# A change to a kernel

A Trainium2 kernel in raw Bass. Each change is traced through the code before it is run; then its result is given, and at the end why.

## The inputs

From the reference program:

~~~python
kernel_name = 'mk_recurrent_d1_jaxref_r8_0f5f28'
~~~

The reference program's inputs, by name, type and shape:

~~~text
L0_attn_hidden_states: float32 [2, 1024, 512]
L0_attn_Wqkv: float32 [1536, 512]
L0_attn_q_ln_w: float32 [512]
L0_attn_q_ln_b: float32 [512]
L0_attn_k_ln_w: float32 [512]
L0_attn_k_ln_b: float32 [512]
L0_attn_Wout: float32 [512, 512]
L0_ffn_gate_w: int32 [512, 1792]
L0_ffn_gate_z: int32 [4, 1792]
L0_ffn_gate_s: float32 [4, 1792]
L0_ffn_up_w: int32 [512, 1792]
L0_ffn_up_z: int32 [4, 1792]
L0_ffn_up_s: float32 [4, 1792]
L0_ffn_down_w: int32 [1792, 512]
L0_ffn_down_z: int32 [14, 512]
L0_ffn_down_s: float32 [14, 512]
~~~

## The kernel

This version passes the check below. Parts that the changes do not touch are left out, as marked.

~~~python
from contextlib import ExitStack
import concourse.bass as bass
from concourse import mybir
F32 = mybir.dt.float32
F32R = mybir.dt.float32r
BF16 = mybir.dt.bfloat16
I32 = mybir.dt.int32
ALU = mybir.AluOpType
ACT = mybir.ActivationFunctionType
AX = mybir.AxisListType
P = 128
BATCH, SEQ, D = 2, 1024, 512
HEADS, HD = 32, 16
INNER = 1792
TOK = BATCH * SEQ
TILES = TOK // P
KT = D // P
IT = INNER // P
GH = 4
GROUPS = HEADS // GH
NG = BATCH * GROUPS
QT = SEQ // P
VW = HD + 1
# ... lines 24 to 28 left out
SCALE = HD ** -0.5
ROWS_MAX = 108
ROWS = 111
# ... lines 32 to 37 stand in the diff
        def sem(name):
            return ctx.enter_context(nc.semaphore(name))
        def sb_in(c):
            return lambda name, shape, dt: c.enter_context(nc.sbuf_tensor(name, shape, dt))
        sb = sb_in(ctx)
        bank = [ctx.enter_context(nc.psum_tensor(f"bank{n}", [P, 512], F32)) for n in range(4)]
        pair = [ctx.enter_context(nc.psum_tensor(f"pair{n}", [P, 2, 512], F32)) for n in range(2)]
        wo_hi = sb("wo_hi", [P, KT, D], F32R)
        wo_lo = sb("wo_lo", [P, KT, D], F32R)
        ident = sb("ident", [P, P], F32)
        identb = sb("identb", [P, P], BF16)
# ... lines 49 to 57 stand in the diff
        def as_slot(t, **sizes):
            flat = t[:, :, :].rearrange("p k s -> p (k s)").bitcast(BF16)
# ... lines 60 to 66 stand in the diff
            raw_out = sa("raw_out", [P, KT, D], F32)
            wq_hi = sa("wq_hi", [P, KT, 3 * D], F32R)
            wq_lo = sa("wq_lo", [P, KT, 3 * D], F32R)
            lnb = sa("lnb", [P, 4, D], F32)
# ... lines 71 to 81 left out
            mvq = sa("mvq", [P, 2, 2], F32)
            vex = sa("vex", [P, 3], F32)
# ... lines 84 to 90 stand in the diff
            ks.append(sbb("ks1", [P, GH, SEQ], BF16))
# ... lines 92 to 105 stand in the diff
            xc_lo = sc("xc_lo", [P, KT, 512], F32R)
            ws_hi = [sc(f"ws_hi{n}", [P, 3, 512], F32R) for n in range(2)]
            ws_lo = [sc(f"ws_lo{n}", [P, 3, 512], F32R) for n in range(2)]
            h_hi = [sc(f"h_hi{n}", [P, 512], F32R) for n in range(2)]
# ... lines 110 to 115 stand in the diff
        stk_in = [[sem(f"stk_in{n}_{b}") for b in range(2)] for n in range(2)]
        LOADS = (16 * 15, 16 * 14)
        def load(sp, i, s, b):
            cols = slice(b * 512, (b + 1) * 512)
            p0 = (i % 2) * 64
            for r, both in enumerate(((0, 0), (1, 0), (2, 0), (0, 1), (1, 1), (0, 2))):
                rows = slice(r * HD, (r + 1) * HD)
                src = stk[:, bass.ds(i // GROUPS, 1), bass.ds(p0, 64), bass.ds((i % GROUPS) // 2, 1), :, :]
                for a, dst in enumerate((qs[s][rows, b, :, :], ks[s][rows, :, cols])):
                    part = src[a].rearrange("a (j c) k w s -> w c (a j) (k s)", j=GH)[both[a]]
                    sp.dma_start(dst, part[:, :, cols]).then_inc(stk_in[s][b], 16)
            g = i % GROUPS
            sp.dma_start(qs[s][96:ROWS_MAX, b, :, :], qrows[bass.ds(g, 1), :, :, cols].rearrange("a p j s -> (a p) j s"))\
              .then_inc(stk_in[s][b], 16)
            sp.dma_start(ks[s][96:ROWS, :, cols], krows[bass.ds(g, 1), :, :, cols].rearrange("a p j s -> (a p) j s"))\
              .then_inc(stk_in[s][b], 16)
# ... lines 132 to 165 stand in the diff
        parts_of_plan = (spread(LATE[HEAD:], 0, OWN_END), spread(EARLY[:LATER_KEYS], OWN_END - 1, LOW_AT),
# ... lines 167 to 175 stand in the diff
        HEAD_ORDER = EARLY + LATE[:HEAD]
        PREP = len(HEAD_ORDER)
        number = ({x: n for n, x in enumerate(order)}, {x: n for n, x in enumerate(own)})
        def at(x, last):
            return number[last is True][x]
        def ring_bank(x, last):
            return b_m[(PREP + at(x, last)) % 3]
# ... lines 183 to 207 stand in the diff
        setup_done = sem("setup_done")
        whi_done, wlo_done = sem("whi_done"), sem("wlo_done")
        x_stat, x_mv, x_var, x_rstd, xn_done = sem("x_stat"), sem("x_mv"), sem("x_var"), sem("x_rstd"), sem("xn_done")
        xt_ps, xhi_done, xlo_done = sem("xt_ps"), sem("xhi_done"), sem("xlo_done")
        proj_v, proj_q, proj_k = sem("proj_v"), sem("proj_q"), sem("proj_k")
        v_copy, v_clip, v_out = sem("v_copy"), sem("v_clip"), [sem(f"v_out{u}") for u in range(2)]
        qk_clip, qk_stat, qk_mv, qk_mid = sem("qk_clip"), sem("qk_stat"), sem("qk_mv"), sem("qk_mid")
        qk_var, qk_rstd, qk_ln = sem("qk_var"), sem("qk_rstd"), sem("qk_ln")
# ... lines 216 to 232 left out
        with nc.Block() as block:
            @block.sync
            def _(sp):
# ... lines 236 to 244 left out
                def body(c, s, q, first, last):
                    if last:
                        for n in range(2):
                            sp.wait_ge(v_out[n], 8 * QT)
                            sp.wait_ge(part_out[n], 8 * QT)
                        for b in (1, 0):
                            load(sp, 0, 0, b)
                    for u in range(2):
                        t = 2 * c + u
                        if not last:
# ... lines 255 to 261 stand in the diff
                        sp.dma_start(vscr[t // QT, t % QT], vst[:, u, :, :].rearrange("p (g h) w -> p g (h w)", g=GROUPS))\
                          .then_inc(v_out[u], 16)
# ... lines 264 to 375 left out
            def _(dve):
# ... lines 377 to 444 left out
                def body(c, s, q, first, last):
                    for u in range(2):
# ... lines 447 to 473 left out
                        aggr(t, 0)
                        if prev:
# ... lines 476 to 486 stand in the diff
                for a in range(2):
                    rescale(t, a)
                for n in range(FILL_A, FILL_B):
                    take(dve, EARLY[n], b_m[n % 3], n)
                for a in range(2):
# ... lines 492 to 498 stand in the diff
                    pe.wait_ge(xn_done, t + 1)
                    if not (isinstance(t, int) and t < 1):
                        pe.wait_ge(xlo_done, t)
                    for kt in range(KT):
                        mm = pe.transpose(b_xt[:, kt * P:(kt + 1) * P], xn[:, kt * P:(kt + 1) * P], ident[:, :])
                    mm.then_inc(xt_ps, 1)
# ... lines 505 to 534 left out
                            qk_trans(t - 1)
                        project(t, u, 1, b_k, proj_k, (qk_clip, 2 * t))
# ... lines 537 to 542 stand in the diff
                    if n < 3:
# ... lines 544 to 546 left out
                    score(pe, 0, pc, b_m[n % 3], n)
# ... lines 548 to 567 stand in the diff
                    body(2 * ip + s, s, ip, None)
            for s in range(2):
                body(NG - 2 + s, s, NG // 2 - 1, s == 1)
        with nc.Block() as block:
            @block.sync
            def _(sp):
                def half_job(jj):
                    if not (isinstance(jj, int) and jj == 0):
                        sp.wait_ge(z_mul, jj)
                    sp.dma_start(zst[:, :].bitcast(I32), z_all[bass.ds(jj, 1), :].to_broadcast([P, HALF])).then_inc(z_in, 16)
# ... lines 578 to 584 stand in the diff
                def body(i, s, ip, last):
# ... lines 586 to 589 left out
                    else:
# ... lines 591 to 620 stand in the diff
                    pool.wait_ge(z_conv, jj + 1)
                    apart(pool, "pool")
                    pool.tensor_tensor(w, w, zst[:, :], ALU.subtract).then_inc(z_sub, 1)
# ... lines 624 to 640 stand in the diff
            @block.scalar
            def _(act):
                def send_d(s, b, done):
                    act.dma_start(qs[s][ROWS_MAX:ROWS, b, :, :].rearrange("a j (t c) -> a (j t) c", c=P), dt_sb[b][:, :])\
                       .then_inc(done, 16)
                def send_d1(s, count, n):
                    act.wait_ge(s_full[0], count)
                    act.activation(dt_sb[1][:, :], pair[0][0:48, 0, 0:P // 2].bitcast(BF16), ACT.Copy).then_inc(d_copied, 1)
                    act.wait_ge(d_copied, n)
                    send_d(s, 1, d1_in)
                def exps(i, e, p, last):
# ... lines 652 to 654 left out
                    act.activation(pr[e % 3][:, 2 * p:2 * p + 2, 0:w], pair[p][:, :, 0:w], ACT.Exp, scale=SCALE)\
# ... lines 656 to 661 stand in the diff
                    act.wait_ge(z_in, 48 * jj + 48)
# ... lines 663 to 682 left out
                        convert(3 * ip + 1)
# ... lines 684 to 714 stand in the diff
                def body(i, s, ip, last):
                    for h in range(PLACES):
                        ring(i, plan[h], last)
# ... lines 718 to 720 left out
            def _(pe):
                def ring(i, s, work, last=None):
# ... lines 723 to 738 stand in the diff
                def slot0_free(i, e, last):
                    if e == D1_AT + 1 and not last:
# ... lines 741 to 743 left out
                def second(i, s, e, p):
# ... lines 745 to 752 left out
                    mm.then_inc(s_full[p], 1)
                def pv(i, s, e):
                    qb, kt, c0 = STEPS[e]
                    pe.wait_ge(exp_done, 2 * NSTEP * i + 2 * e + 2)
                    if kt == 0:
                        pe.wait_ge(ot_done, EXTRA + 2 * i + 1 - qb)
                    for j in range(GH):
                        mm = pe.matmul(b_o[32 * j:32 * j + VW, c0:512], vs[s][:, kt, j * VW:(j + 1) * VW],
# ... lines 761 to 776 stand in the diff
                            pe.wait_ge(d1_in, 16 * i + 16)
# ... lines 778 to 800 left out
        def w_cols(n, it):
            rows = w_f[:, n * KT * INNER:(n + 1) * KT * INNER].rearrange("p (k c) -> p k c", k=KT)
# ... lines 803 to 809 stand in the diff
            sem("gu_done"), sem("silu_done"), sem("h_mul"), sem("hh_done"), sem("hl_done"), sem("down_done"))
        y_sum, y_silu, y_mul, y_add = sem("y_sum"), sem("y_silu"), sem("y_mul"), sem("y_add")
# ... lines 812 to 818 stand in the diff
            body(NB - 1, True)
        with nc.Block() as block:
            @block.sync
            def _(sp):
                def slot_used(b, u):
# ... lines 824 to 829 stand in the diff
                    if not last:
# ... lines 831 to 833 left out
                    for u in range(4):
                        if last:
                            sp.wait_ge(*((y_add, u // 2 + 1) if u % 2 else (xuse_p, C_P + 4 * b + u // 2 + 1)))
                        else:
                            sp.wait_ge(xuse_p, C_P + 4 * b + u + 1)
                        sp.dma_start(out_t[4 * b + u], s_sb[:, u, :]).then_inc(o_stored[u], 16)
                blocks(sp, body)
                for n in range(4):
# ... lines 842 to 848 stand in the diff
                    return pool.tensor_tensor(dst, src, hi.bitcast(F32), ALU.subtract)
                def w_gu(b, it):
                    s = it % 2
                    pool.wait_ge(wg_hi, IT * b + it + 1)
                    for n in range(2):
                        mm = low(ws_lo[s][:, n, :].rearrange("p (k c) -> p k c", k=KT), w_cols(n, it),
                                 ws_hi[s][:, n, :].rearrange("p (k c) -> p k c", k=KT))
                    mm.then_inc(wg_lo, 1)
# ... lines 857 to 863 left out
                def body(b, last):
# ... lines 865 to 873 left out
                    for u in range(4):
# ... lines 875 to 878 left out
                        pool.tensor_tensor(s_sb[:, u, :], s_sb[:, u, :], xin_c[:, u, :], ALU.add).then_inc(xuse_p, 1)
                blocks(pool, body)
            @block.scalar
# ... lines 882 to 895 stand in the diff
                def copy_s(b, u):
                    act.wait_ge(s_proj, 4 * b + u + 1)
                    act.wait_ge(o_stored[u], 16 * b + 16)
                    copy(s_sb[:, u, :], y[u][:, :]).then_inc(s_cp, 1)
                def w_gu(b, it):
                    for n in range(2):
                        mm = copy(ws_hi[it % 2][:, n, :].rearrange("p (k c) -> p k c", k=KT), w_cols(n, it))
                    mm.then_inc(wg_hi, 1)
                def w_d(b, it):
                    if it > 1 or (it == 0 and not isinstance(b, int)):
                        act.wait_ge(down_done, IT * b + it - 1)
                    copy(ws_hi[it % 2][:, 2, :], w_down(it)).then_inc(wd_hi, 1)
# ... lines 908 to 928 stand in the diff
                        act.activation(sg[it % 2][:, :], pair[it % 2][:, 0, :], ACT.Silu).then_inc(silu_done, 1)
                        if it + 2 < IT:
                            w_gu(b, it + 2)
                        elif it + 2 == IT and not last:
                            w_gu(b + 1, 0)
                        act.wait_ge(h_mul, IT * b + it + 1)
# ... lines 935 to 946 stand in the diff
                        if u < 3:
# ... lines 948 to 952 left out
                        act.activation(sg[u % 2][:, :], y[u][:, :], ACT.Silu).then_inc(y_silu, 1)
                blocks(act, body)
            @block.vector
            def _(dve):
                def norm(b, u, loaded):
                    t = 4 * b + u
                    dve.wait_ge(xc_in[u], loaded)
                    if u > 1:
# ... lines 961 to 969 stand in the diff
                    cols = slice(u * P, (u + 1) * P)
                    dve.tensor_tensor(xc_lo[:, :, cols], pair[u // 2][:, u % 2, :].rearrange("p (k c) -> p k c", k=KT),
                                      xc_hi[:, :, cols].bitcast(F32), ALU.subtract).then_inc(xc_l, 1)
                for u in range(4):
# ... lines 974 to 988 stand in the diff
                    if not last:
                        for u in range(4):
                            lo_x(b + 1, u)
                    for u in range(4):
                        dve.wait_ge(y_silu, C_YS + 4 * b + u + 1)
                        dve.tensor_tensor(s_sb[:, u, :], sg[u % 2][:, :], s_sb[:, u, :], ALU.mult).then_inc(y_mul, 1)
                        if last and u % 2:
                            dve.wait_ge(y_mul, 4 * b + u + 1)
                            dve.wait_ge(xc_in[u], 32 * b + 32)
                            dve.tensor_tensor(s_sb[:, u, :], s_sb[:, u, :], xin_c[:, u, :], ALU.add).then_inc(y_add, 1)
# ... lines 999 to 1013 stand in the diff
                        pe.wait_ge(h_mul, IT * b - 1 + u // 2)
                    for k in range(KT):
                        mm = pe.transpose(pair[u // 2][:, u % 2, k * P:(k + 1) * P], xnc[:, u % 2, k * P:(k + 1) * P], ident[:, :])
                    mm.then_inc(xc_tr, 1)
# ... lines 1018 to 1035 stand in the diff
                        for k in range(KT):
                            cols = slice(k * P, (k + 1) * P)
                            for n, (l, r) in enumerate(terms(ws_hi[s][:, g, cols], ws_lo[s][:, g, cols], xc_hi[:, k, :], xc_lo[:, k, :])):
                                mm = pe.matmul(pair[s][:, g, :], l, r, start=(k == 0 and n == 0), stop=(k == KT - 1 and n == 2))
                    mm.then_inc(gu_done, 1)
                def down(b, it):
# ... lines 1042 to 1045 left out
                    pe.wait_ge(hl_done, C_HL + IT * b + it + 1)
                    for t in range(4):
                        cols = slice(t * P, (t + 1) * P)
                        for n, (l, r) in enumerate(terms(h_hi[s][:, cols], h_lo[s][:, cols], ws_hi[s][:, 2, :], ws_lo[s][:, 2, :])):
                            mm = pe.matmul(y[t][:, :], l, r, start=(it == 0 and n == 0), stop=(it == IT - 1 and n == 2))
                        if it == IT - 1 and t < 3:
                            mm.then_inc(y_sum, 1)
                    mm.then_inc(down_done, 1)
# ... lines 1054 to 1068 stand in the diff
                        elif not last:
                            for u in range(4):
# ... lines 1071 to 1081 left out
    tri = np.zeros((P, 512), np.float32)
    tri[:, 512 - P:] = np.where(np.arange(P)[None, :] <= np.arange(P)[:, None], 0.0, -1e30)
    behind = np.where(np.arange(P)[:, None] > np.arange(P)[None, :], -1e30, 0.0).astype(np.float32)
# ... lines 1085 to 1094 left out
        for i, part in enumerate((h[n], mid[n], low[n])):
# ... lines 1096 to 1135 left out
~~~

## The check

Each version is built for the chip and then run in the instruction-level simulator with its race detector on. The run must end, and the outputs must be finite and agree with the reference within bounds. A version can fail by a data race, a semaphore race, a deadlock, NaN or inf, wrong values, a read of memory that it has not written, or a refusal by the build. The simulator fills memory that was never written with NaN and refuses most reads of bytes that still belong to an earlier tile.

## Change 1, to the kernel above

~~~diff
--- before.py
+++ after.py
@@ -32,6 +32,7 @@
 def build(nc, x, wproj, lnw, w_all, z_all, s_all, ident_in, identb_in, tri_in, behind_in, qrows, krows, out):
     stk = nc.dram_tensor("stk", [2, BATCH, P, KT, 3, SEQ], BF16).ap()
     vscr = nc.dram_tensor("vscr", [BATCH, QT, P, GROUPS, GH * VW], F32).ap()
+    oscr = nc.dram_tensor("oscr", [TOK // 512, GROUPS, P, 512], F32).ap()
     x_t = x.rearrange("b (t p) d -> (b t) p d", p=P)
     out_t = out.rearrange("b (t p) d -> (b t) p d", p=P)
     with ExitStack() as ctx:
@@ -49,9 +50,11 @@
         xmean = sb("xmean", [P, TILES], F32)
         xrstd = sb("xrstd", [P, TILES], F32)
         sg0 = sb("sg0", [P, 512], F32)
-        tri = sg0
-        mx0 = sb("mx0", [P, GH, 4], F32)
-        mx1 = sb("mx1", [P, 2, GH, 4], F32)
+        behind = sb("behind", [P, P], BF16)
+        mx0 = sb("mx0", [P, 2, 4, GH], F32)
+        mx1 = sb("mx1", [P, 3, 4, GH], F32)
+        dneg0 = sb("dneg0", [P, 16], F32)
+        dneg1 = sb("dneg1", [P, 16], F32)
         s_sb = sb("s_sb", [P, 4, 512], F32)
         xin_c = sb("xin_c", [P, 4, D], F32)
         oin_v = sb("oin_v", [P, QT * GH * VW], F32)
@@ -60,7 +63,6 @@
             return flat.rearrange("p (b j s) -> p b j s", j=GH, **sizes)
         qs, ks = [as_slot(s_sb, b=2)], [as_slot(xin_c, b=1)[:, 0]]
         vs = [oin_v[:, :].rearrange("p (t w) -> p t w", t=QT)]
-        oin = oin_v[:, 0:D]
         with ExitStack() as ca:
             sa = sb_in(ca)
             raw_qkv = sa("raw_qkv", [P, KT, 3 * D], F32)
@@ -84,7 +86,8 @@
             rsq = sa("rsq", [P, 2], F32)
             mhalf = sa("mhalf", [P, 1], F32)
         w_f = sb("w_f", [P, JOBS * INNER], F32)
-        o_sb = sb("o_sb", [P, NG, QT, GH * HD], F32)
+        num_c = sb("num_c", [P, KT, 512], F32)
+        den_c = sb("den_c", [P, KT, 512], F32)
         with ExitStack() as cb:
             sbb = sb_in(cb)
             qs.append(sbb("qs1", [P, 2, GH, 512], BF16))
@@ -92,14 +95,11 @@
             vs.append(sbb("vs1", [P, QT, GH * VW], F32))
             pr = [sbb(f"pr{n}", [P, GH, 512], F32) for n in range(3)]
             ot = sbb("ot", [P, 512], F32)
-            behind = sbb("behind", [P, P], BF16)
             zst = sbb("zst", [P, HALF], F32)
             sst = sbb("sst", [P, HALF], F32)
-            dneg = sbb("dneg", [P, 16], F32)
             dres = sbb("dres", [P, 16], F32)
             d3 = sbb("d3", [P, 3, 16], BF16)
             dt_sb = [sbb(f"dt{n}", [48, P], BF16) for n in range(2)]
-            rec = sbb("rec", [P, 2, 4, GH], F32)
         with ExitStack() as cc:
             sc = sb_in(cc)
             xc_hi = sc("xc_hi", [P, KT, 512], F32R)
@@ -110,6 +110,8 @@
             h_lo = [sc(f"h_lo{n}", [P, 512], F32R) for n in range(2)]
             sg = [sg0, sc("sg1", [P, 512], F32)]
             xnc = sc("xnc", [P, 2, D], F32)
+            oc_hi = sc("oc_hi", [P, KT, 512], F32R)
+            oc_lo = sc("oc_lo", [P, KT, 512], F32R)
         passed = {kind: sem(f"passed_{kind}") for kind in ("pool", "dve", "pe", "sp")}
         def apart(eng, kind):
             eng.sem_inc(passed[kind], 1)
@@ -132,34 +134,41 @@
             if b == 0:
                 sp.dma_start(vs[s][:, :, :], vscr[i // GROUPS, :, :, g, :].rearrange("t p w -> p t w"))\
                   .then_inc(stk_in[s][b], 16)
-        m_full, m_free, mx1_done, tri_done = sem("m_full"), sem("m_free"), sem("mx1_done"), sem("tri_done")
+        m_full, m_free, mx_set = sem("m_full"), sem("m_free"), sem("mx_set")
+        neg0_done, neg1_done, behind_in_sb = sem("neg0_done"), sem("neg1_done"), sem("behind_in_sb")
         b_m, b_o = bank[0:3], bank[3]
         STEPS = [(qb, kt, max(0, (kt - 4 * qb) * P)) for qb in (1, 0) for kt in range(4 * qb + 4)]
         NSTEP = len(STEPS)
         FIRST = 8
         diag = [kt >= 4 * qb for qb, kt, _ in STEPS]
-        def pieces(tiles):
-            return [(qt, j, k0, min(512, (qt + 1) * P - k0))
-                    for qt in tiles for j in range(GH) for k0 in range(0, (qt + 1) * P, 512)]
-        EARLY = sorted(pieces(range(4, 8)), key=lambda pc: -pc[2])
-        LATE = pieces(range(4))
-        HEAD = 8
-        LATER_KEYS = len(EARLY) // 2
+        def pieces(qt):
+            out = [(qt, qt * P, P, 0, GH)]
+            for k0 in range(0, qt * P, 512):
+                w = min(512, qt * P - k0)
+                n = 1 if w > 256 else 512 // w
+                out += [(qt, k0, w, j0, n) for j0 in range(0, GH, n)]
+            return out
+        def columns(pc):
+            return pc[2] * pc[4] * (2 if pc[1] == pc[0] * P else 1)
+        EARLY = sorted(sum((pieces(qt) for qt in range(4, 8)), []), key=lambda pc: pc[1] == 0)
+        LATE = sum((pieces(qt) for qt in range(4)), [])
+        HEAD = 5
+        LATER_KEYS = sum(pc[1] > 0 for pc in EARLY)
         PLACES = 3 * NSTEP
         OWN_END = 8
         LOW_AT = 15
         EARLY_END = 28
-        TAIL = 6
-        BEFORE = 4
-        D0_AT, D1_AT, O1_AT = 5, 10, 9
+        TAIL = 2
+        BEFORE = 1
+        D0_AT, D1_AT = 5, 10
         JOB_AT = 6
         def spread(lot, lo, hi):
             width = [w for e in range(NSTEP) for w in (512 - STEPS[e][2], 512 - STEPS[e][2], 512 - STEPS[e - 1][2])]
-            total, work = sum(width[lo:hi]), sum(pc[3] + 60 for pc in lot)
+            total, work = sum(width[lo:hi]), sum(columns(pc) + 60 for pc in lot)
             out, at, passed = {h: [] for h in range(PLACES)}, 0, 0
             for h in range(lo, hi):
                 passed += width[h]
-                while at < len(lot) and (h == hi - 1 or sum(pc[3] + 60 for pc in lot[:at]) < work * passed / total):
+                while at < len(lot) and (h == hi - 1 or sum(columns(pc) + 60 for pc in lot[:at]) < work * passed / total):
                     out[h].append(lot[at])
                     at += 1
             return out
@@ -167,9 +176,8 @@
                          spread(EARLY[LATER_KEYS:], LOW_AT, EARLY_END), spread(LATE[:HEAD - TAIL], EARLY_END, PLACES))
         plan = {h: sum((part[h] for part in parts_of_plan), []) for h in range(PLACES)}
         plan[3 * D0_AT + 2].append("D0")
-        plan[3 * O1_AT + 2].append("O1")
-        tail = LATE[HEAD - TAIL:HEAD] + ["O0"]
-        own = [x for h in range(PLACES) for x in plan[h] if x in LATE[HEAD:] or isinstance(x, str)] + ["O0"]
+        tail = LATE[HEAD - TAIL:HEAD]
+        own = [x for h in range(PLACES) for x in plan[h] if x in LATE[HEAD:] or isinstance(x, str)]
         order = [x for h in range(PLACES) for x in plan[h]] + tail
         RING = len(order)
         assert RING % 3 == 0
@@ -183,25 +191,30 @@
         def base(i):
             return PREP + RING * i
         def take(dve, pc, b, n):
-            qt, j, k0, w = pc
-            src = b[:, 0:w]
-            dst = mx0[:, j, qt:qt + 1] if qt < 4 else mx1[:, k0 // 512, j, qt - 4:qt - 3]
+            qt, k0, w, j0, n_heads = pc
+            part = (2 if qt > 3 else 1) if k0 == qt * P else k0 // 512
+            dst = (mx0[:, part, qt, j0:j0 + n_heads] if qt < 4 else mx1[:, part, qt - 4, j0:j0 + n_heads])
             dve.wait_ge(m_full, n + 1)
-            if k0 + w == (qt + 1) * P:
-                apart(dve, "dve")
-                dve.tensor_tensor_reduce(out=src, in0=src, in1=tri[:, 512 - w:512], scale=1.0,
-                                         scalar=-3.0e38, op0=ALU.add, op1=ALU.max, accum_out=dst).then_inc(m_free, 1)
-            else:
-                dve.tensor_reduce(dst, src, AX.X, ALU.max).then_inc(m_free, 1)
+            dve.tensor_reduce(dst, b[:, 0:n_heads * w].rearrange("p (j c) -> p j c", c=w), AX.X, ALU.max).then_inc(m_free, 1)
         def score(pe, s, pc, b, n):
-            qt, j, k0, w = pc
+            qt, k0, w, j0, n_heads = pc
             if not (isinstance(n, int) and n < 3):
                 pe.wait_ge(m_free, n - 2)
-            pe.matmul(b[:, 0:w], qs[s][0:ROWS_MAX, qt // 4, j, (qt % 4) * P:(qt % 4 + 1) * P],
-                      ks[s][0:ROWS_MAX, j, k0:k0 + w], start=True, stop=True).then_inc(m_full, 1)
-        def over_halves(dve, n):
+            mask = k0 == qt * P
+            if mask:
+                pe.matmul(b[:, :], behind[:, :], identb[:, :].unsqueeze(1).to_broadcast([P, GH, P]), start=True, stop=False)
+            for j in range(n_heads):
+                mm = pe.matmul(b[:, j * w:(j + 1) * w], qs[s][0:ROWS_MAX, qt // 4, j0 + j, (qt % 4) * P:(qt % 4 + 1) * P],
+                               ks[s][0:ROWS_MAX, j0 + j, k0:k0 + w], start=not mask, stop=not mask or j == n_heads - 1)
+            mm.then_inc(m_full, 1)
+        def negate0(dve, n):
             dve.wait_ge(m_free, n)
-            dve.tensor_tensor(mx1[:, 0, :, :], mx1[:, 0, :, :], mx1[:, 1, :, :], ALU.max).then_inc(mx1_done, 1)
+            dve.tensor_reduce(dneg0[:, :].rearrange("p (j t) -> p j t", j=GH), mx0[:, :, :, :].rearrange("p c t j -> p j t c"),
+                              AX.X, ALU.max, negate=True).then_inc(neg0_done, 1)
+        def negate1(dve, n):
+            dve.wait_ge(m_free, n)
+            dve.tensor_reduce(dneg1[:, :].rearrange("p (j t) -> p j t", j=GH), mx1[:, :, :, :].rearrange("p c t j -> p j t c"),
+                              AX.X, ALU.max, negate=True).then_inc(neg1_done, 1)
         raw_in, x_in = [sem(f"raw_in{kt}") for kt in range(KT)], [sem(f"x_in{u}") for u in range(2)]
         cst_in, lnw_in, wo_in = sem("cst_in"), sem("lnw_in"), sem("wo_in")
         wo_hi_done, wo_lo_done = sem("wo_hi_done"), sem("wo_lo_done")
@@ -255,7 +268,7 @@
                             sp.wait_ge(xn_done, t + 1)
                             sp.dma_start(xin[:, u, :], x_t[t + 2]).then_inc(x_in[u], 16)
                         if first and u == 1:
-                            sp.dma_start(tri[:, :], tri_in).then_inc(tri_done, 16)
+                            sp.dma_start(behind[:, :], behind_in).then_inc(behind_in_sb, 16)
                             sp.dma_start(raw_out[:, :, :], wproj[:, :, 3 * D:].rearrange("k p c -> p k c"))\
                               .then_inc(wo_in, 16)
                         sp.wait_ge(v_clip, t + 1)
@@ -476,11 +489,13 @@
                             residual(t - 1, 1 - u, 1, s if u == 1 else 1 - s)
                 tile_pairs(dve, body)
                 t = TILES - 1
-                dve.wait_ge(tri_done, 16)
+                dve.memset(mx0[:, :, :, :], -3.0e38).then_inc(mx_set, 1)
+                dve.memset(mx1[:, :, :, :], -3.0e38).then_inc(mx_set, 1)
                 clip(t, 1)
                 stats(t, 1)
                 center(t, 0)
                 aggr(t, 1)
+                dve.wait_ge(mx_set, 2)
                 for n in range(FILL_A):
                     take(dve, EARLY[n], b_m[n % 3], n)
                 center(t, 1)
@@ -492,7 +507,7 @@
                     residual(t, 1, a, 1)
                 for n in range(FILL_B, len(EARLY)):
                     take(dve, EARLY[n], b_m[n % 3], n)
-                over_halves(dve, len(EARLY))
+                negate1(dve, len(EARLY))
             @block.tensor
             def _(pe):
                 def x_trans(t):
@@ -537,6 +552,7 @@
                 tile_pairs(pe, body)
                 for n, pc in enumerate(EARLY):
                     if n == 0:
+                        pe.wait_ge(behind_in_sb, 16)
                         pe.wait_ge(stk_in[0][1], LOADS[1])
                     if n == LATER_KEYS:
                         pe.wait_ge(stk_in[0][0], LOADS[0])
@@ -548,20 +564,27 @@
         xc_in, xuse_d, xuse_p = [sem(f"xc_in{n}") for n in range(4)], sem("xuse_d"), sem("xuse_p")
         def load_x(sp, b, u):
             sp.dma_start(xin_c[:, u, :], x_t[4 * b + u]).then_inc(xc_in[u], 16)
-        mask_in = sem("mask_in")
         s_full = [sem(f"s_full{n}") for n in range(2)]
         exp_done, pv_done = sem("exp_done"), sem("pv_done")
         d_chain, d_copied, d0_in, d1_in = sem("d_chain"), sem("d_copied"), sem("d0_in"), sem("d1_in")
-        ot_done, rec_done, o_clear = sem("ot_done"), sem("rec_done"), sem("o_clear")
+        ot_done, o_clear, ot_out, on_in = sem("ot_done"), sem("o_clear"), sem("ot_out"), sem("on_in")
         z_in, z_conv, z_sub, z_mul = sem("z_in"), sem("z_conv"), sem("z_sub"), sem("z_mul")
         USES = (NSTEP + 1, NSTEP)
         D1_USE = D1_AT + 1
         EXTRA = 1
         PV0 = 3
+        CH = 4
+        OT0 = 16
         def full(i, e, p, last):
             return USES[p] * i + e + 1 + (1 + (e > D1_AT and not last) if p == 0 else 0)
         def full_d1(i):
             return USES[0] * i + D1_USE + 2
+        def load_on(sp, b):
+            for n, g in enumerate(range(GROUPS)):
+                rows = slice((g % 2) * 64, (g % 2) * 64 + 64)
+                src = oscr[bass.ds(b, 1), g, :, :].rearrange("a (j r) s -> (a j) r s", j=GH)
+                sp.dma_start(num_c[rows, g // 2, :], src[:, 0:HD, :]).then_inc(on_in, 16)
+                sp.dma_start(den_c[rows, g // 2, :], src[:, HD:HD + 1, :].to_broadcast([GH, HD, 512])).then_inc(on_in, 16)
         def groups(eng, body):
             with eng.Fori(0, NG // 2 - 1) as ip:
                 for s in range(2):
@@ -578,7 +601,11 @@
                     sp.dma_start(sst[:, :], s_all[bass.ds(jj, 1), :].to_broadcast([P, HALF])).then_inc(z_in, 16)
                     sp.dma_start(w_f[:, bass.ds(jj * HALF, HALF)].bitcast(I32), w_all[bass.ds(jj, 1)].rearrange("a p c -> (a p) c"))\
                       .then_inc(z_in, 16)
-                sp.dma_start(behind[:, :], behind_in).then_inc(mask_in, 16)
+                def store_o(i, k):
+                    sp.wait_ge(ot_done, EXTRA + 2 * i + k + 1)
+                    apart(sp, "sp")
+                    dst = oscr[bass.ds(2 * (i // GROUPS) + 1 - k, 1), bass.ds(i % GROUPS, 1), :, :]
+                    sp.dma_start(dst.rearrange("a b p s -> (a b p) s"), ot[:, :]).then_inc(ot_out, 16)
                 for b in (1, 0):
                     load(sp, 1, 1, b)
                 half_job(0)
@@ -591,30 +618,34 @@
                         sp.wait_ge(pv_done, PV0 + NSTEP * i)
                         for u in range(4):
                             load_x(sp, 0, u)
+                        sp.wait_ge(ot_out, OT0 + 16 * 2 * GROUPS)
+                        load_on(sp, 0)
                     if last is None:
                         sp.wait_ge(pv_done, PV0 + NSTEP * i + FIRST)
                         apart(sp, "sp")
                         load(sp, i + 2, s, 1)
+                    store_o(i, 0)
+                    if last is None:
                         sp.wait_ge(pv_done, PV0 + NSTEP * i + NSTEP)
                         apart(sp, "sp")
                         load(sp, i + 2, s, 0)
+                    store_o(i, 1)
                 groups(sp, body)
+                sp.wait_ge(ot_out, OT0 + 16 * 2 * NG)
             @block.gpsimd
             def _(pool):
                 pool.sem_inc(ot_done, EXTRA)
                 pool.sem_inc(pv_done, PV0)
-                def chain(mx, n):
-                    apart(pool, "pool")
-                    pool.tensor_scalar(dneg[:, :], mx.rearrange("p j t -> p (j t)"), -1.0, None, ALU.mult).then_inc(d_chain, 1)
-                    pool.wait_ge(d_chain, 5 * n + 1)
+                pool.sem_inc(ot_out, OT0)
+                def chain(dneg, n):
                     apart(pool, "pool")
                     pool.tensor_copy(d3[:, 0, :], dneg[:, :]).then_inc(d_chain, 1)
-                    pool.wait_ge(d_chain, 5 * n + 2)
+                    pool.wait_ge(d_chain, CH * n + 1)
                     pool.tensor_tensor(dres[:, :], dneg[:, :], d3[:, 0, :], ALU.subtract).then_inc(d_chain, 1)
-                    pool.wait_ge(d_chain, 5 * n + 3)
+                    pool.wait_ge(d_chain, CH * n + 2)
                     apart(pool, "pool")
                     pool.tensor_copy(d3[:, 1, :], dres[:, :]).then_inc(d_chain, 1)
-                    pool.wait_ge(d_chain, 5 * n + 4)
+                    pool.wait_ge(d_chain, CH * n + 3)
                     pool.tensor_tensor(d3[:, 2, :], dres[:, :], d3[:, 1, :], ALU.subtract).then_inc(d_chain, 1)
                 def job(jj):
                     w = w_f[:, bass.ds(jj * HALF, HALF)]
@@ -624,17 +655,17 @@
                     pool.wait_ge(z_sub, jj + 1)
                     apart(pool, "pool")
                     pool.tensor_tensor(w, w, sst[:, :], ALU.mult).then_inc(z_mul, 1)
-                pool.wait_ge(mx1_done, 1)
-                chain(mx1[:, 0, :, :], 0)
+                pool.wait_ge(neg1_done, 1)
+                chain(dneg1, 0)
                 def body(i, s, ip, last):
-                    pool.wait_ge(m_free, base(i) + at(LATE[-1], last) + 1)
+                    pool.wait_ge(neg0_done, i + 1)
                     pool.wait_ge(s_full[0], USES[0] * i + 1)
-                    chain(mx0[:, :, :], 2 * i + 1)
+                    chain(dneg0, 2 * i + 1)
                     job(3 * ip + (0, 2)[s])
                     if not last:
-                        pool.wait_ge(mx1_done, i + 2)
+                        pool.wait_ge(neg1_done, i + 2)
                         pool.wait_ge(m_full, base(i) + at("D0", last) + 1)
-                        chain(mx1[:, 0, :, :], 2 * i + 2)
+                        chain(dneg1, 2 * i + 2)
                     if s == 0:
                         job(3 * ip + 1)
                 groups(pool, body)
@@ -656,6 +687,7 @@
                        .then_inc(exp_done, 1)
                 def copy_o(i, k):
                     act.wait_ge(pv_done, PV0 + NSTEP * i + (FIRST, NSTEP)[k])
+                    act.wait_ge(ot_out, OT0 + 16 * (2 * i + k))
                     act.activation(ot[:, :], b_o[:, :], ACT.Copy).then_inc(ot_done, 1)
                 def convert(jj):
                     w = w_f[:, bass.ds(jj * HALF, HALF)]
@@ -684,31 +716,20 @@
                 groups(act, body)
             @block.vector
             def _(dve):
-                def normalise(i, k, last):
-                    work, qb = ("O1", "O0")[k], 1 - k
-                    dve.wait_ge(m_full, base(i) + at(work, last) + 1)
-                    src = ring_bank(work, last)[:, :].rearrange("p (t j w) -> p t j w", t=4, j=GH)
-                    dve.reciprocal(rec[:, k, :, :], src[:, :, :, HD]).then_inc(rec_done, 1)
-                    dve.wait_ge(rec_done, 2 * i + k + 1)
-                    dst = o_sb[:, bass.ds(i, 1), 4 * qb:4 * qb + 4, :].rearrange("p a t (j d) -> p (a t) j d", j=GH)
-                    dve.tensor_tensor(dst, src[:, :, :, 0:HD], rec[:, k, :, :].unsqueeze(3).to_broadcast([P, 4, GH, HD]),
-                                      ALU.mult).then_inc(m_free, 1)
                 def ring(i, work, last=None):
                     for x in work:
                         if x == "D0":
                             dve.wait_ge(m_full, base(i) + at(x, last) + 1)
                             apart(dve, "dve")
                             dve.tensor_copy(dt_sb[0][:, :], ring_bank(x, last)[0:48, 0:P // 2].bitcast(BF16)).then_inc(m_free, 1)
-                        elif isinstance(x, str):
-                            normalise(i, int(x == "O0"), last)
                         elif x in LATE[HEAD:] or not last:
-                            if x == EARLY[0]:
-                                dve.wait_ge(d_chain, 10 * i + 1)
-                            if x == LATE[0]:
-                                dve.wait_ge(d_chain, 10 * i + 6)
                             take(dve, x, ring_bank(x, last), base(i) + at(x, last))
                             if x == EARLY[-1]:
-                                over_halves(dve, base(i) + at(x, last) + 1)
+                                dve.wait_ge(d_chain, 2 * CH * i + CH)
+                                negate1(dve, base(i) + at(x, last) + 1)
+                            if x == LATE[-1]:
+                                dve.wait_ge(d_chain, 2 * CH * i + CH)
+                                negate0(dve, base(i) + at(x, last) + 1)
                 dve.memset(b_o[:, :], 0.0).then_inc(o_clear, 1)
                 for n in range(len(EARLY), PREP):
                     take(dve, HEAD_ORDER[n], b_m[n % 3], n)
@@ -723,16 +744,13 @@
                     for x in work:
                         if isinstance(x, str):
                             pe.wait_ge(m_free, base(i) + at(x, last) - 2)
-                            if x == "D0":
-                                trans_d(2 * i + 1, ring_bank(x, last), m_full)
-                            else:
-                                trans_o(i, int(x == "O0"), ring_bank(x, last))
+                            trans_d(2 * i + 1, ring_bank(x, last), m_full)
                         elif x in LATE[HEAD:]:
                             score(pe, s, x, ring_bank(x, last), base(i) + at(x, last))
                         elif not last:
                             score(pe, 1 - s, x, ring_bank(x, last), base(i) + at(x, last))
                 def trans_d(n, to, done):
-                    pe.wait_ge(d_chain, 5 * n + 5)
+                    pe.wait_ge(d_chain, CH * n + CH)
                     apart(pe, "pe")
                     pe.transpose(to[0:48, 0:P // 2].bitcast(BF16), d3[:, :, :].rearrange("p a b -> p (a b)"), identb[:, :])\
                       .then_inc(done, 1)
@@ -761,16 +779,10 @@
                                        pr[e % 3][:, j, 0:512 - c0], start=(kt == 0), stop=(kt == 4 * qb + 3),
                                        tile_position=(0, 32 * j))
                     mm.then_inc(pv_done, 1)
-                def trans_o(i, k, to):
-                    pe.wait_ge(ot_done, EXTRA + 2 * i + k + 1)
-                    for t in range(4):
-                        mm = pe.transpose(to[:, t * P:(t + 1) * P], ot[:, t * P:(t + 1) * P], ident[:, :])
-                    mm.then_inc(m_full, 1)
                 for n in range(len(EARLY), PREP):
                     score(pe, 0, HEAD_ORDER[n], b_m[n % 3], n)
                 trans_d(0, pair[0][:, 0, :], s_full[0])
                 pe.wait_ge(o_clear, 1)
-                pe.wait_ge(mask_in, 16)
                 def body(i, s, ip, last):
                     for e in range(NSTEP):
                         if e == 0:
@@ -803,7 +815,7 @@
             return rows[:, :, it * P:(it + 1) * P]
         def w_down(it):
             return w_f[:, 2 * KT * INNER + it * D:2 * KT * INNER + (it + 1) * D]
-        o_in, o_tr, o_hi, o_lo, s_proj, s_cp = sem("o_in"), sem("o_tr"), sem("o_hi"), sem("o_lo"), sem("s_proj"), sem("s_cp")
+        o_rec, o_div, o_hi, o_lo, s_proj, s_cp = sem("o_rec"), sem("o_div"), sem("o_hi"), sem("o_lo"), sem("s_proj"), sem("s_cp")
         xc_tr, xc_h, xc_l = sem("xc_tr"), sem("xc_h"), sem("xc_l")
         wg_hi, wg_lo, wd_hi, wd_lo = sem("wg_hi"), sem("wg_lo"), sem("wd_hi"), sem("wd_lo")
         gu_done, silu_done, h_mul, hh_done, hl_done, down_done = (
@@ -812,7 +824,9 @@
         o_stored = [sem(f"o_stored{n}") for n in range(4)]
         y = bank
         NB = TOK // 512
-        C_P, C_OTR, C_YS, C_HL, C_ST = 4, 1, 4, 2, 16
+        C_P, C_YS, C_HL, C_ST = 4, 4, 2, 16
+        ON = 16 * 2 * GROUPS
+        ON_AT = 4
         def blocks(eng, body):
             with eng.Fori(0, NB - 1) as b:
                 body(b, False)
@@ -824,6 +838,10 @@
                     sp.wait_ge(xuse_p, 4 * b + u + 1)
                     sp.wait_ge(xuse_d, 4 * b + u + 1)
                 def body(b, last):
+                    if not last:
+                        sp.wait_ge(o_lo, KT * (b + 1))
+                        apart(sp, "sp")
+                        load_on(sp, b + 1)
                     for u in range(4):
                         slot_used(b, u)
                         load_x(sp, b if last else b + 1, u)
@@ -842,7 +860,7 @@
                     sp.wait_ge(o_stored[n], C_ST + 4 * TILES)
             @block.gpsimd
             def _(pool):
-                for s_, n in ((xuse_p, C_P), (o_tr, C_OTR), (y_silu, C_YS), (hl_done, C_HL),
+                for s_, n in ((xuse_p, C_P), (y_silu, C_YS), (hl_done, C_HL),
                               *((o_stored[n], C_ST) for n in range(4))):
                     pool.sem_inc(s_, n)
                 def low(dst, src, hi):
@@ -882,14 +900,11 @@
             def _(act):
                 def copy(dst, src):
                     return act.activation(dst, src, ACT.Copy)
-                def load_o(b, u):
-                    act.wait_ge(o_tr, 4 * b + u + 1)
-                    t = 4 * b + u
-                    src = o_sb[:, bass.ds((t // QT) * GROUPS, GROUPS), bass.ds(t % QT, 1), :]
-                    copy(oin[:, :].rearrange("p (g a w) -> p g a w", g=GROUPS, a=1), src).then_inc(o_in, 1)
-                def hi_o(b, u):
-                    act.wait_ge(o_tr, C_OTR + 4 * b + u + 1)
-                    copy(h_hi[u % 2][:, :], pair[1][:, u % 2, :]).then_inc(o_hi, 1)
+                def hi_o(b, k):
+                    act.wait_ge(o_div, KT * b + k + 1)
+                    if not isinstance(b, int) or b > 0:
+                        act.wait_ge(s_proj, 4 * b)
+                    copy(oc_hi[:, k, :], num_c[:, k, :]).then_inc(o_hi, 1)
                 def hi_x(b, u):
                     act.wait_ge(xc_tr, 4 * b + u + 1)
                     copy(xc_hi[:, :, u * P:(u + 1) * P], pair[u // 2][:, u % 2, :].rearrange("p (k c) -> p k c", k=KT)).then_inc(xc_h, 1)
@@ -908,21 +923,13 @@
                 w_gu(0, 0)
                 for u in range(4):
                     hi_x(0, u)
-                load_o(0, 0)
                 w_gu(0, 1)
+                for k in range(KT):
+                    hi_o(0, k)
                 w_d(0, 0)
                 def body(b, last):
-                    load_o(b, 1)
-                    hi_o(b, 0)
-                    load_o(b, 2)
-                    hi_o(b, 1)
-                    copy_s(b, 0)
-                    load_o(b, 3)
-                    hi_o(b, 2)
-                    copy_s(b, 1)
-                    hi_o(b, 3)
-                    copy_s(b, 2)
-                    copy_s(b, 3)
+                    for u in range(4):
+                        copy_s(b, u)
                     for it in range(IT):
                         act.wait_ge(gu_done, IT * b + it + 1)
                         act.wait_ge(hl_done, IT * b + it + 1)
@@ -935,12 +942,13 @@
                         if it > 1:
                             act.wait_ge(down_done, IT * b + it - 1)
                         copy(h_hi[it % 2][:, :], sg[it % 2][:, :]).then_inc(hh_done, 1)
+                        if ON_AT < it <= ON_AT + KT and not last:
+                            hi_o(b + 1, it - ON_AT - 1)
                         if it + 1 < IT:
                             w_d(b, it + 1)
                         elif not last:
                             for u in range(4):
                                 hi_x(b + 1, u)
-                            load_o(b + 1, 0)
                             w_gu(b + 1, 1)
                             w_d(b + 1, 0)
                     for u in range(4):
@@ -961,9 +969,15 @@
                         dve.wait_ge(xc_tr, 4 * b + u - 1)
                     dve.tensor_scalar(xnc[:, u % 2, :], xin_c[:, u, :], xmean[:, bass.ds(t, 1)], xrstd[:, bass.ds(t, 1)],
                                       ALU.subtract, ALU.mult).then_inc(xuse_d, 1)
-                def lo_o(b, u):
-                    dve.wait_ge(o_hi, 4 * b + u + 1)
-                    dve.tensor_tensor(h_lo[u % 2][:, :], pair[1][:, u % 2, :], h_hi[u % 2][:, :].bitcast(F32), ALU.subtract)\
+                def divide(b, k):
+                    if k == 0:
+                        dve.wait_ge(on_in, ON * (b + 1))
+                    dve.reciprocal(den_c[:, k, :], den_c[:, k, :]).then_inc(o_rec, 1)
+                    dve.wait_ge(o_rec, KT * b + k + 1)
+                    dve.tensor_tensor(num_c[:, k, :], num_c[:, k, :], den_c[:, k, :], ALU.mult).then_inc(o_div, 1)
+                def lo_o(b, k):
+                    dve.wait_ge(o_hi, KT * b + k + 1)
+                    dve.tensor_tensor(oc_lo[:, k, :], num_c[:, k, :], oc_hi[:, k, :].bitcast(F32), ALU.subtract)\
                        .then_inc(o_lo, 1)
                 def lo_x(b, u):
                     dve.wait_ge(xc_h, 4 * b + u + 1)
@@ -974,15 +988,21 @@
                     norm(0, u, 16)
                 for u in range(4):
                     lo_x(0, u)
+                for k in range(KT):
+                    divide(0, k)
+                for k in range(KT):
+                    lo_o(0, k)
                 def body(b, last):
-                    for u in range(4):
-                        lo_o(b, u)
                     for it in range(IT):
                         s = it % 2
                         dve.wait_ge(silu_done, IT * b + it + 1)
                         dve.tensor_tensor(sg[s][:, :], pair[s][:, 1, :], sg[s][:, :], ALU.mult).then_inc(h_mul, 1)
                         dve.wait_ge(hh_done, IT * b + it + 1)
                         dve.tensor_tensor(h_lo[s][:, :], sg[s][:, :], h_hi[s][:, :].bitcast(F32), ALU.subtract).then_inc(hl_done, 1)
+                        if ON_AT <= it < ON_AT + KT and not last:
+                            divide(b + 1, it - ON_AT)
+                        if ON_AT + 2 <= it < ON_AT + 2 + KT and not last:
+                            lo_o(b + 1, it - ON_AT - 2)
                         if it >= IT - 2 and not last:
                             for u in range(2 * (it - IT + 2), 2 * (it - IT + 3)):
                                 norm(b + 1, u, 32 * b + 32)
@@ -999,15 +1019,6 @@
                 blocks(dve, body)
             @block.tensor
             def _(pe):
-                def trans_o(b, u):
-                    if u == 0:
-                        pe.wait_ge(xc_l, 4 * b + 4)
-                    pe.wait_ge(o_in, 4 * b + u + 1)
-                    if u > 1:
-                        pe.wait_ge(o_lo, 4 * b + u - 1)
-                    for k in range(KT):
-                        mm = pe.transpose(pair[1][:, u % 2, k * P:(k + 1) * P], oin[:, k * P:(k + 1) * P], ident[:, :])
-                    mm.then_inc(o_tr, 1)
                 def trans_x(b, u):
                     pe.wait_ge(xuse_d, 4 * b + u + 1)
                     if not isinstance(b, int) and u % 2 == 0:
@@ -1018,18 +1029,19 @@
                 def terms(l_hi, l_lo, r_hi, r_lo):
                     return (l_lo, r_hi), (l_hi, r_lo), (l_hi, r_hi)
                 def s_project(b, u):
-                    pe.wait_ge(o_lo, 4 * b + u + 1)
+                    if u == 0:
+                        pe.wait_ge(o_lo, KT * b + KT)
                     pe.wait_ge(y_silu, 4 * b + u + 1)
                     for k in range(KT):
-                        cols = slice(k * P, (k + 1) * P)
-                        for n, (l, r) in enumerate(terms(h_hi[u % 2][:, cols], h_lo[u % 2][:, cols], wo_hi[:, k, :], wo_lo[:, k, :])):
+                        cols = slice(u * P, (u + 1) * P)
+                        for n, (l, r) in enumerate(terms(oc_hi[:, k, cols], oc_lo[:, k, cols], wo_hi[:, k, :], wo_lo[:, k, :])):
                             mm = pe.matmul(y[u][:, :], l, r, start=(k == 0 and n == 0), stop=(k == KT - 1 and n == 2))
                     mm.then_inc(s_proj, 1)
                 def gate_up(b, it):
                     s = it % 2
                     pe.wait_ge(wg_lo, IT * b + it + 1)
-                    if it == 1:
-                        pe.wait_ge(o_lo, 4 * b + 4)
+                    if it == 0:
+                        pe.wait_ge(xc_l, 4 * b + 4)
                     elif it > 1:
                         pe.wait_ge(h_mul, IT * b + it - 1)
                     for g in range(2):
@@ -1054,15 +1066,9 @@
                 for u in range(4):
                     trans_x(0, u)
                 def body(b, last):
-                    trans_o(b, 0)
                     gate_up(b, 0)
-                    trans_o(b, 1)
-                    s_project(b, 0)
-                    trans_o(b, 2)
-                    s_project(b, 1)
-                    trans_o(b, 3)
-                    s_project(b, 2)
-                    s_project(b, 3)
+                    for u in range(4):
+                        s_project(b, u)
                     for it in range(IT):
                         if it + 1 < IT:
                             gate_up(b, it + 1)
~~~

### Trace

1. Hunks, in order.
- `oscr` [4, 8, 128, 512] F32 in DRAM.
- `tri` goes; `behind` moves out; `mx0`, `mx1` get new shapes; `dneg0/1` are new.
- `oin` and `o_sb` go; `num_c`, `den_c` come. `rec` and `dneg` leave the second stage. `oc_hi`, `oc_lo` join the third.
- New `pieces`, HEAD 5, TAIL 2, "O0"/"O1" removed.
- New `take`, `score`, `negate0/1`.
- `behind` DMA, memsets and PE wait in the first block.
- `ot_out`, `on_in`, `load_on`, `store_o`; `chain` shrinks to 4 increments; `copy_o` gains a wait; ring and `trans_o` edits.
- Third stage: `divide`, `hi_o`, `lo_o`, `s_project`, `gate_up` rewritten.

2. Piece counts. qt 0..3 give 1, 2, 3, 5 (qt 2: w=256, n=2; qt 3: w=384, n=1), so LATE is 11. qt 4..7 give 5, 6, 7, 9, so EARLY is 27. Pieces with `pc[1] > 0`: 1+2+3+5 = 11 = LATER_KEYS, and the sort puts them first. The order holds 6+27+3, "D0" and 2 tail pieces: 39. `assert RING % 3 == 0` holds. PREP is 32, and `ring_bank` continues the same rotation as `n % 3`.

3. Does `score` build the causal mask correctly? The mask matmul gives out[m, (j,c)] = behind[c, m], which is -1e30 for key c > query m. It starts the whole bank; the four head matmuls use start=False and add. Multi-head unmasked pieces use start=True each on disjoint columns. By the Trainium skill (PSUM) the flag clears bits, not data, so earlier heads survive. Width n_heads*w never exceeds 512. The values are right.

4. Are all maxima cells written? qt 0 never writes part 0 of `mx0`; qt 4 never writes part 1 of `mx1`. Both are memset to -3.0e38, and `dve.wait_ge(mx_set, 2)` precedes the first take. Diagonals land in part 1 (`mx0`) and part 2 (`mx1`), apart from `k0 // 512`. Closed.

5. `behind`: DMA then `pe.wait_ge(behind_in_sb, 16)` before score 0, and the block end orders stage two, so dropping `mask_in` is safe. `identb` has its first-block load in left-out lines. FILL_A and FILL_B are also left out, so their relation to 27 is not visible.

6. Chain counts. chain(n) ends at 4n+4. `negate0` of group i waits 8i+4, i.e. chain(2i), later than chain(2i-1), the last reader of `dneg0`. `negate1` waits the same, and chain(2i) is exactly the last reader of `dneg1`. For i=0 both wait 4, met by chain 0. Pool waits neg0_done i+1, then neg1_done i+2; the initial `negate1` supplies 1. `trans_d(n)` waits 4n+4. d3 reuse: chain(2i+1) waits `s_full[0]` at USES[0]*i+1, chain(2i+2) waits D0's m_full. Closed.

7. Can the takes overwrite `mx` before a negate reads it? Both are DVE instructions in strict FIFO. LATE[-1] falls at h ≤ 7, and EARLY[0] at h ≥ 7 after it in the list. `negate0`'s d_chain wait also implies the earlier `negate1` finished. For `mx0`, the m_free waits of later takes stand between. Closed. Pool now reads only `dneg`, so the removed d_chain waits are not missed.

8. Last group: own has 6 LATE pieces and "D0"; `negate0` still fires on LATE[-1], EARLY is skipped, and pool skips chain(2i+2). Consistent.

9. `ot`. copy_o(i,k) waits 16+16(2i+k); store_o adds 16 after ot_done 1+2i+k+1. Copy and store alternate, so only one store is in flight and no partial count can satisfy a wait. Target block 2*(i//8)+1-k: k=0 is qb=1. Right.

10. Does the new order deadlock? copy_o(i,1) needs store_o(i,0), which SP issues after the half jobs of body i. A half job waits z_mul, which needs pool's job and ACT's convert. If `convert(3 * ip + 1)` followed copy_o(i,1) on ACT while SP had to issue half_job(3ip+2) first, the three would circle. The SP half-job lines and the ACT body are left out; the printed lines do not show this circle. It stays an open risk. copy_o(i,0) needs only store_o(i-1,1), which follows pv_done of group i-1: no circle there.

11. `load_on`: rows (g%2)*64+16j+r, slot g//2, is channel 64g+16j+r, matching `wo_hi`. Sources are rows 32j..32j+15, with row 32j+16 for the sum; `ot` is copied whole, after `b_o` was memset. [4,16,512] into [64,512] has equal counts; `send_d` likewise pairs [3,16,128] with [48,128]. 16 DMAs of 16 give 256 = ON. Block 0 is loaded after ot_out 16+256, i.e. after 16 serial stores. Other blocks follow the final 16+512 wait.

12. SBUF sum for stage three, bytes per partition. wo 16384, ident 512, identb 256, stats 128, sg0 2048, behind 256, mx 320, dneg 128, s_sb 8192, xin_c 8192, oin_v 2176, w_f 86016 (12*1792*4, by its slices), num/den 16384: 140992. Then xc 16384, ws 24576, h 8192, sg1 2048, xnc 4096, oc 16384: 212672. The Trainium skill (SBUF) gives 224-16 KiB, about 208 KiB. It fits by a small margin; the sum before was 212160.

13. Third stage loops. DVE divides block b+1 at it 4..7, ACT `hi_o` at it 5..8, DVE `lo_o` at it 6..9: each consumer comes later, with no circle. `divide` waits 256(b+2), met by loads 0..b+1. SP reloads `num_c` only after o_lo 4(b+1). `oc_hi` is overwritten after s_proj 4(b+1), and `oc_lo` inherits that through o_hi.

14. With `hi_o` gone from `h_hi`, what guards `h_hi` at it 0 and 1 against down(b-1, 12/13)? ACT's `copy_s` waits s_proj of block b, which PE issues after those downs, and matmuls complete in order. `h_lo` follows hh_done. pair[1] at it=1: `gate_up(b, 0)` waits xc_l 4b+4, covering both transposed halves. Closed.

15. The riskiest printed access is the overwrite of `ot` while SP stores it, closed by `act.wait_ge(ot_out, OT0 + 16 * (2 * i + k))`. What remains is the hidden ACT/SP ordering of step 10, then the small SBUF margin. No printed line fails, so the forecast is a pass, with deadlock the leading alternative.

Verdict before the run: it passes the check (chance of passing: 71 in 100).

### Result

The version passed the check. It also gave the right result on a Trainium2 chip.

## Why change 1 passed

A near version failed with a data race:

~~~text
RaceCondition: Single-core race (core 0)
WRITE(num_c) without proper synchronization with prior op READ(num_c) which is DVE instruction #956, but this WRITE is only synchronized with DVE instructions through #955. The current op is SDMA packets on HWDGE queue of SP (qSPDynamicHW) engines 0,1,2,3 (#629 on engine 0).
Prior Instruction I-6559 : DVE TensorTensor wait:S[o_hi]>=1 out=[dt.float32r@oc_lo_set:[[2048, 128], [1, 512]]] in=[dt.float32@num_c_set:[[2048, 128], [1, 512]], dt.float32@oc_hi_set:[[2048, 128], [1, 512]]] op=AluOpType.subtract  update:S[o_lo]++1
[cut]
~~~

From that version to this one:

~~~diff
--- before.py
+++ after.py
@@ -840,5 +840,5 @@
                 def body(b, last):
                     if not last:
-                        sp.wait_ge(o_div, KT * (b + 1))
+                        sp.wait_ge(o_lo, KT * (b + 1))
                         apart(sp, "sp")
                         load_on(sp, b + 1)
~~~

The place most easily broken is the reuse of `num_c`. In the third stage SP runs `load_on(sp, b + 1)`, which overwrites `num_c` and `den_c` by DMA. After `divide` the same tile has two more readers: ACT's `hi_o` copies `num_c[:, k, :]` to `oc_hi`, and DVE's `lo_o` subtracts `oc_hi` from it.

The passing version waits `sp.wait_ge(o_lo, KT * (b + 1))`. Each `lo_o` adds 1, so 4(b+1) means all four slices of block b have had their last read. Every `lo_o` first waits for `o_hi`, so ACT's reads are covered too.

The near version waited for `o_div` at the same count. That proves only that the four divisions are done. Its message shows exactly this: the SP queue's write of `num_c` is ordered with DVE only through #955, while DVE #956, a subtract with `wait:S[o_hi]>=1` and `update:S[o_lo]++1`, still reads `num_c`. That is `lo_o(0, 0)`, the first read after the last multiply.

The deciding rule comes from the code and the message: a DMA that refills a tile must be ordered after its last reader, not only after its last writer.

The trace in hindsight. The forecast was right. Step 13 decided it: "SP reloads `num_c` only after o_lo 4(b+1)" is the line whose absence made the near version race, though step 15 named `ot` as the riskiest access.

Step 7 is false where it says "the m_free waits of later takes stand between": `take` waits on `m_full`; the printed `m_free` waits are in `score`, `negate0`, `negate1` and PE's `ring` for "D0".

The counts 27, 11, 39 and 256 and the 212672 bytes recount correctly. Step 10 rested on the left-out SP and ACT lines; the pass settles that no such circle exists. The pass also settles that the small margin of step 12 was enough for the build. Step 5 left `FILL_A` and `FILL_B` open.

To carry over. When a DMA refills a tile that is modified in place and then split into high and low parts, list every reader after the in-place write and check that the refill is ordered after all of them, here by waiting for `o_lo` rather than `o_div`.
